# A change to a kernel

A Trainium2 kernel in Tile for eight cores. Each change is traced through the code before it is run; then its result is given, and at the end why.

## The inputs

From the reference program:

~~~python
kernel_name = 'mk_prb_d1_jaxref_r8_5c60a5'
~~~

The reference program's inputs, by name, type and shape, before any split over the cores:

~~~text
L0_attn_x: bfloat16 [16, 256, 128]
L0_attn_Wq: bfloat16 [128, 128]
L0_attn_bq: bfloat16 [128]
L0_attn_Wk: bfloat16 [128, 128]
L0_attn_bk: bfloat16 [128]
L0_attn_Wv: bfloat16 [128, 128]
L0_attn_bv: bfloat16 [128]
L0_attn_Wo: bfloat16 [128, 128]
L0_attn_bo: bfloat16 [128]
L0_attn_R: bfloat16 [8, 8]
L0_ffn_router_w: bfloat16 [8, 128]
L0_ffn_w1: bfloat16 [8, 512, 128]
L0_ffn_b1: bfloat16 [8, 512]
L0_ffn_w2: bfloat16 [8, 128, 512]
L0_ffn_b2: bfloat16 [8, 128]
~~~

## The kernel

This version passes the check below.

~~~python
import math
from concourse import bass, mybir
BF = mybir.dt.bfloat16
F32 = mybir.dt.float32
U32 = mybir.dt.uint32
AF = mybir.ActivationFunctionType
ALU = mybir.AluOpType
AX = mybir.AxisListType
ET = mybir.EngineType
E, NT, C = 8, 4, 128
MESH = ("core_a", "core_b", "hbm")
AG = "R p f -> S p R f"
def input_shard_spec():
    return {
        "L0_attn_x": (MESH, None, None),
        "L0_ffn_w1": (MESH, None, None),
        "L0_ffn_b1": (MESH, None),
        "L0_ffn_w2": (MESH, None, None),
    }
def kernel(tc, ins, outs):
    nc = tc.nc
    with tc.sbuf_pool(name="const", bufs=1) as cp, tc.sbuf_pool(name="work", bufs=1) as wp, \
            tc.sbuf_pool(name="hp", bufs=14) as hp, tc.sbuf_pool(name="tmpp", bufs=3) as tmpp, tc.tile_pool(name="dp", bufs=1, space=bass.MemoryType.DRAM) as dp, \
            tc.psum_pool(name="at", bufs=2) as atp, tc.psum_pool(name="hq", bufs=4) as hqp, \
            tc.psum_pool(name="yp", bufs=2) as yp:
        with tc.manual_schedule(engines={ET.PE, ET.Activation, ET.DVE, ET.Pool, ET.SP}):
            body(tc, nc, ins, outs, cp, wp, hp, tmpp, dp, atp, hqp, yp)
def body(tc, nc, ins, outs, cp, wp, hp, tmpp, dp, atp, hqp, yp):
    x = ins["L0_attn_x"]
    W = [ins["L0_attn_W" + s] for s in "qkvo"]
    bq, bk, bv, bo = (ins["L0_attn_b" + s] for s in "qkvo")
    R = ins["L0_attn_R"]
    rw = ins["L0_ffn_router_w"]
    w1, b1, w2, b2 = (ins["L0_ffn_" + s] for s in ("w1", "b1", "w2", "b2"))
    out = outs[0]
    D = C - 1
    nc.scalar.preload_act_table_set("natural_log_exp_and_others")
    x_sb = cp.tile([128, NT, C], BF, name="x_sb")
    w1n = cp.tile([128, 4, C], BF, name="w1n")
    w2n = cp.tile([128, 512], BF, name="w2n")
    wn = cp.tile([128, 4, C], BF, name="wn")
    b1n = cp.tile([128, 4], BF, name="b1n")
    rw_sb = cp.tile([E, C], BF, name="rw_sb")
    w1f = cp.tile([128, 4, C], BF, name="w1f")
    wf = cp.tile([128, 3, C], BF, name="wf")
    bG = cp.tile([128, C], BF, name="bG")
    rr = cp.tile([128, 8], BF, name="rr")
    nc.sync.dma_start(out=x_sb[:, 0:2, :], in_=x[0, :, :].rearrange("(p j) c -> p j c", j=2))
    nc.scalar.dma_start(out=w1n[:], in_=w1[0, :, :].rearrange("(p j) c -> p j c", j=4))
    nc.sync.dma_start(out=x_sb[:, 2:4, :], in_=x[1, :, :].rearrange("(j p) c -> p j c", j=2))
    nc.scalar.dma_start(out=wn[:, 0, :], in_=W[0][:, :])
    nc.sync.dma_start(out=wn[:, 2, :], in_=W[2][:, :])
    nc.scalar.dma_start(out=wn[:, 1, :], in_=W[1][:, :])
    nc.sync.dma_start(out=w2n[:], in_=w2[0, :, :])
    nc.scalar.dma_start(out=rr[:], in_=R[:, :].rearrange("(o d) m -> o d m", o=1).broadcast_to([16, 8, 8]))
    nc.sync.dma_start(out=rw_sb[:], in_=rw[:, :])
    nc.sync.dma_start(out=wn[:, 3, :], in_=W[3][:, :])
    ones = cp.tile([128, 128], BF, name="ones")
    nc.vector.memset(ones[:], 1.0)
    ident = cp.tile([128, 128], BF, name="ident")
    nc.gpsimd.affine_select(out=ident[:], in_=ones[:], compare_op=ALU.is_equal, fill=0.0, base=0, pattern=[[-1, 128]], channel_multiplier=1)
    nc.gpsimd.dma_start(out=b1n[:], in_=b1[0, :].rearrange("(p j) -> p j", j=4))
    bqkv = cp.tile([128, 3], BF, name="bqkv")
    for k, bb in enumerate((bq, bk, bv)):
        nc.gpsimd.dma_start(out=bqkv[:, k:k + 1], in_=bb[:].rearrange("(p o) -> p o", o=1))
    warm = cp.tile([128, 512], BF, name="warm")
    nc.vector.memset(warm[:], 1.0)
    eps = cp.tile([128, 1], F32, name="eps")
    nc.vector.memset(eps[:], 1e-5)
    eps8 = cp.tile([128, 1], F32, name="eps8")
    nc.vector.memset(eps8[:], 1e-8)
    xn = wp.tile([128, NT, C], BF, name="xn")
    nc.vector.memset(xn[:, :, D:C], 1.0)
    gateb = wp.tile([128, NT, C], BF, name="gateb")
    nc.vector.memset(gateb[:], 0.0)
    nc.vector.memset(gateb[:, :, 32:33], 1.0)
    nc.vector.memset(bG[:], 0.0)
    nc.sync.dma_start(out=bG[0:8, :], in_=b2[:, :])
    nc.sync.dma_start(out=bG[32:33, :], in_=bo[:].rearrange("(o c) -> o c", o=1))
    w1o = wp.tile([128, 512], BF, name="w1o")
    w2o = wp.tile([128, 512], BF, name="w2o")
    w1a = wp.tile([128, E, 512], BF, name="w1a")
    w2a = wp.tile([128, E, 512], BF, name="w2a")
    every0 = wp.tile([128, 8, 256], BF, name="every0")
    every2 = dp.tile([8, 128, 128], BF, name="every2")
    every3 = dp.tile([8, 128, 128], BF, name="every3")
    with tc.collective(replica_groups=[list(range(8))], shared_outs=[w1a[:], w2a[:], every0[:], every2[:], every3[:]], sems=5) as cc:
        bd = cp.tile([128, 16, 8], BF, name="bd")
        nc.gpsimd.affine_select(out=bd[:], in_=ones[:].rearrange("p (h m) -> p h m", m=8), compare_op=ALU.is_ge, fill=0.0, base=0, pattern=[[-8, 16], [0, 8]], channel_multiplier=1)
        nc.gpsimd.affine_select(out=bd[:], in_=bd[:], compare_op=ALU.is_ge, fill=0.0, base=7, pattern=[[8, 16], [0, 8]], channel_multiplier=-1)
        bdf = bd[:].rearrange("p h m -> p (h m)")
        bdneg = cp.tile([128, 128], BF, name="bdneg")
        nc.vector.tensor_scalar(bdneg[:], bdf, -0.5, None, ALU.mult)
        def warmup(n, cols=512):
            ps = atp.tile([128, 512], F32, name="wps", tag="at")
            for _ in range(n):
                nc.tensor.matmul(ps[:, 0:cols], lhsT=ones[:], rhs=warm[:, 0:cols], start=True, stop=True)
        warmup(4)
        def tr(ps, srcs, at=0):
            for i, s in enumerate(srcs):
                nc.tensor.transpose(ps[:, at + i * 128:at + (i + 1) * 128], s, ident[:])
        def tps(pool, tag):
            return pool.tile([128, 1024], BF, name="tps", tag=tag)
        xT = wp.tile([128, 512], BF, name="xT")
        xnT = wp.tile([128, 512], BF, name="xnT")
        psx = tps(hqp, "h")
        tr(psx, [x_sb[:, t, :] for t in range(NT)])
        st = wp.tile([128, NT, 6], F32, name="st")
        mv = wp.tile([128, NT, 2], F32, name="mv")
        rstd = wp.tile([128, NT, 1], F32, name="rstd")
        lnv = wp.tile([128, NT, 1], F32, name="lnv")
        warmup(3, 128)
        for t in range(2):
            nc.vector.bn_stats(st[:, t, :], x_sb[:, t, :])
        nc.vector.tensor_tensor(w1f[:, 0:2, 0:D], w1n[:, 0:2, D:C].broadcast_to([128, 2, D]), w1n[:, 0:2, 0:D], ALU.subtract)
        nc.vector.tensor_scalar(w1f[:, :, D:C], b1n[:].rearrange("p (j o) -> p j o", o=1), -1.0, None, ALU.mult)
        for j in (2, 3):
            nc.scalar.activation(w1f[:, j, 0:D], w1n[:, j, 0:D], AF.Identity, bias=w1n[:, j, D:C], scale=-1.0)
        ps1 = [tps(hqp, "h"), tps(hqp, "h")]
        for k in range(2):
            tr(ps1[k], [w1f[:, 2 * k + j, :] for j in range(2)])
            nc.scalar.copy(w1o[:, k * 256:(k + 1) * 256], ps1[k][:, 0:256])
        warmup(6, 128)
        for t in range(2, 4):
            nc.vector.bn_stats(st[:, t, :], x_sb[:, t, :])
        for t in range(NT):
            nc.vector.bn_aggr(mv[:, t, :], st[:, t, :])
        nc.scalar.activation(lnv[:], mv[:, :, 1:2], AF.Ln, bias=eps[:])
        nc.scalar.activation(rstd[:], lnv[:], AF.Exp, scale=-0.5)
        nc.scalar.copy(xT[:], psx[:, 0:512])
        def gather(k, dst, src, pat=AG):
            inc = cc.remote_dma_broadcast_einops(dst, src, remote_sem=cc.sems[k], repeat=pat)
            cc.wait_inc(cc.sems[k], inc, acquire=[dst])
        gather(0, w1a[:], w1o[:])
        nc.vector.tensor_tensor(wf[:, :, 0:D], wn[:, 0:3, 0:D], wn[:, 0:3, D:C].broadcast_to([128, 3, D]), ALU.subtract)
        nc.vector.tensor_copy(wf[:, :, D:C], bqkv[:].rearrange("p (k o) -> p k o", o=1))
        for t in range(NT):
            (nc.vector if t < 3 else nc.gpsimd).tensor_scalar(xn[:, t, 0:D], x_sb[:, t, 0:D], mv[:, t, 0:1], rstd[:, t, :], ALU.subtract, ALU.mult)
        bdr = cp.tile([128, 16, 8], BF, name="bdr")
        nc.gpsimd.tensor_mul(bdr[:], bd[:], rr[:].rearrange("p (o m) -> p o m", o=1).broadcast_to([128, 16, 8]))
        bdrf = bdr[:].rearrange("p h m -> p (h m)")
        wT = cp.tile([128, 520], BF, name="wT")
        ps5 = tps(atp, "at")
        nc.tensor.transpose(ps5[:, 512:520], rw_sb[:], ident[0:8, 0:8])
        tr(ps5, [wf[:, 1, :], wf[:, 0, :], wf[:, 2, :], wn[:, 3, :]])
        nc.scalar.copy(wT[:], ps5[:, 0:520])
        wkT, wqT, wvT, woT, rwT = (wT[:, a:b] for a, b in ((0, 128), (128, 256), (256, 384), (384, 512), (512, 520)))
        w2v = w2n[:].rearrange("c (p j) -> c j p", j=4)
        ps2 = tps(hqp, "h")
        tr(ps2, [w2v[:, j, :] for j in range(4)])
        nc.scalar.copy(w2o[:], ps2[:, 0:512])
        gather(1, w2a[:], w2o[:])
        isq = 1.0 / math.sqrt(8.0)
        wR = cp.tile([128, 2, 128], BF, name="wR")
        wrp = hqp.tile([128, 512], F32, name="wrp", tag="h")
        ps4 = tps(atp, "at")
        warmup(8, 128)
        for t in range(2):
            tr(ps4, [xn[:, t, :]], t * 128)
        nc.vector.tensor_copy(xnT[:, 0:256], ps4[:, 0:256])
        for k in range(2):
            nc.tensor.matmul(wrp[:, k * 128:(k + 1) * 128], lhsT=wf[:, k, :], rhs=bdrf, start=True, stop=True)
        ps4 = tps(hqp, "h")
        for t in range(2, 4):
            tr(ps4, [xn[:, t, :]], t * 128)
        nc.vector.tensor_copy(xnT[:, 256:512], ps4[:, 256:512])
        nc.vector.tensor_scalar(wR[:].rearrange("p a b -> p (a b)"), wrp[:, 0:256], isq, None, ALU.mult)
        lgs = wp.tile([128, NT + 1, E], F32, name="lgs")
        lg = hqp.tile([128, 512], F32, name="lg", tag="h")
        for t in range(NT):
            nc.tensor.matmul(lg[:, t * 8:t * 8 + 8], lhsT=xT[:, t * 128:(t + 1) * 128], rhs=rwT, start=True, stop=True)
        nc.tensor.matmul(lg[:, 32:40], lhsT=ones[:], rhs=rwT, start=True, stop=True)
        nc.vector.tensor_copy(lgs[:].rearrange("p t e -> p (t e)"), lg[:, 0:40])
        def square(nm, wt):
            ps = atp.tile([128, 512], F32, name="ps" + nm, tag="at")
            nc.tensor.matmul(ps[:], lhsT=wt, rhs=xnT[:], start=True, stop=True)
            t2 = wp.tile([128, 512], BF, name="t2" + nm)
            nc.scalar.activation(t2[:], ps[:], AF.Square, scale=isq)
            return t2
        t2k = square("k", wkT)
        t2q = square("q", wqT)
        vv = wp.tile([128, NT, C], BF, name="vv")
        vps = hqp.tile([128, 512], F32, name="vps", tag="h")
        for t in range(NT):
            sl = slice(t * 128, (t + 1) * 128)
            nc.tensor.matmul(vps[:, sl], lhsT=xnT[:, sl], rhs=wvT, start=True, stop=True)
        nc.vector.tensor_copy(vv[:].rearrange("p t c -> p (t c)"), vps[:])
        bc = [128, NT, E]
        lo = wp.tile([128, NT, E], F32, name="lo")
        nc.gpsimd.tensor_tensor(lo[:], lgs[:, NT:NT + 1, :].broadcast_to(bc), mv[:, :, 0:1].broadcast_to(bc), ALU.mult)
        nc.gpsimd.tensor_tensor(lo[:], lgs[:, 0:NT, :], lo[:], ALU.subtract)
        nc.gpsimd.tensor_tensor(lo[:], lo[:], rstd[:].broadcast_to(bc), ALU.mult)
        iota8 = cp.tile([128, NT, 2, E], U32, name="iota8")
        nc.gpsimd.iota(iota8[:].rearrange("p t k e -> p (t k) e"), pattern=[[0, 2 * NT], [1, E]], base=0, channel_multiplier=0)
        ak = atp.tile([128, 512], F32, name="ak", tag="at")
        for t in range(NT):
            sl = slice(t * 128, (t + 1) * 128)
            nc.tensor.matmul(ak[:, sl], lhsT=xnT[:, sl], rhs=wR[:, 1, :], start=True, stop=False)
            nc.tensor.matmul(ak[:, sl], lhsT=t2k[:, sl], rhs=bdneg[:], start=False, stop=True)
        kp = wp.tile([128, 512], BF, name="kp")
        nc.scalar.activation(kp[:], ak[:], AF.Exp)
        aq = atp.tile([128, 512], F32, name="aq", tag="at")
        nc.tensor.matmul(aq[:], lhsT=wR[:, 0, :], rhs=xnT[:], start=True, stop=False)
        nc.tensor.matmul(aq[:], lhsT=bdneg[:], rhs=t2q[:], start=False, stop=True)
        qp = wp.tile([128, 512], BF, name="qp")
        nc.scalar.activation(qp[:], aq[:], AF.Exp)
        top = wp.tile([128, NT, 8], F32, name="top")
        tix = wp.tile([128, NT, 8], U32, name="tix")
        for t in range(NT):
            nc.vector.max(top[:, t, :], lo[:, t, :])
        for t in range(NT):
            nc.vector.max_index(tix[:, t, :], top[:, t, :], lo[:, t, :])
        pe_ = wp.tile([128, NT, E], F32, name="pe_")
        nc.gpsimd.tensor_tensor(pe_[:], lo[:], top[:, :, 0:1].broadcast_to(bc), ALU.subtract)
        nc.scalar.activation(pe_[:], pe_[:], AF.Exp)
        msk2 = wp.tile([128, NT, 2, E], F32, name="msk2")
        nc.vector.tensor_tensor(msk2[:], iota8[:], tix[:, :, 0:2].rearrange("p t (k o) -> p t k o", o=1).broadcast_to([128, NT, 2, E]), ALU.is_equal)
        msk = wp.tile([128, NT, E], F32, name="msk")
        nc.gpsimd.tensor_tensor(msk[:], msk2[:, :, 0, :], msk2[:, :, 1, :], ALU.add)
        hs, ys = {}, {}
        gate = wp.tile([128, NT, E], F32, name="gate")
        acc = wp.tile([128, NT, C], F32, name="acc")
        mine = wp.tile([128, NT, C], BF, name="mine")
        def hunit(e, t, eng):
            ps = hqp.tile([128, 512], F32, name="hps", tag="h")
            for j in range(4):
                js = slice(j * 128, (j + 1) * 128)
                nc.tensor.matmul(ps[:, js], lhsT=w1a[:, e, js], rhs=xnT[:, t * 128:(t + 1) * 128], start=True, stop=True)
            h = hp.tile([128, 512], BF, name="h", tag="hs")
            if eng == "s":
                nc.scalar.activation(h[:], ps[:], AF.Relu, scale=-1.0)
            else:
                nc.vector.tensor_scalar(h[:], ps[:], -1.0, 0.0, ALU.mult, ALU.max)
            hs[e, t] = h
        units = [(e, t) for e in range(E) for t in (0, 1)] + [(e, 2) for e in range(E)] + [(e, 3) for e in range(E)]
        state = {"h": 0, "y": 0}
        def h_next(eng=None):
            i = state["h"]
            state["h"] += 1
            e, t = units[i]
            hunit(e, t, eng or ("v" if i % 8 in ((2, 5, 7) if i < 16 else (2, 5)) else "s"))
        def y_next():
            i = state["y"]
            state["y"] += 1
            e, t = units[i]
            single = i >= 16
            g, k = divmod(i, 4)
            if single:
                g, k = i, 0
            if k == 0:
                ys[g] = (atp if single and i % 2 else yp).tile([128, 4, C], F32, name="y", tag="at" if single and i % 2 else "y")
            y, h = ys[g], hs[e, t]
            for j in range(4):
                js = slice(j * 128, (j + 1) * 128)
                nc.tensor.matmul(y[:, k, :], lhsT=h[:, js], rhs=w2a[:, e, js], start=(j == 0), stop=(j == 3))
            if single:
                dst = mine if e == E - 1 else acc
                nc.vector.scalar_tensor_tensor(dst[:, t, :], y[:, k, :], gate[:, t, e:e + 1], acc[:, t, :], ALU.mult, ALU.add)
            elif k == 3:
                tmp = tmpp.tile([128, 4, C], BF, name="tmp", tag="tmp")
                if True:
                    gb = gate[:, 0:2, e - 1:e + 1].rearrange("p t e -> p e t").rearrange("p e (t o) -> p e t o", o=1).broadcast_to([128, 2, 2, C])
                    nc.vector.tensor_tensor(tmp[:].rearrange("p (e t) c -> p e t c", e=2), y[:].rearrange("p (e t) c -> p e t c", e=2), gb, ALU.mult)
                    nc.gpsimd.tensor_tensor(acc[:, 0:2, :], acc[:, 0:2, :], tmp[:, 0:2, :], ALU.add)
                    dst = mine if e == E - 1 else acc
                    nc.gpsimd.tensor_tensor(dst[:, 0:2, :], acc[:, 0:2, :], tmp[:, 2:4, :], ALU.add)
            tail = out[:, :, :].rearrange("(r b) (h p) c -> b h r (p c)", b=2, h=2)
            if i == 15:
                gather(2, every0[:], mine[:, 0:2, :].rearrange("p t c -> p (t c)"))
                nc.sync.dma_start(out=out[:, :, :].rearrange("(r b) (p j) c -> b p r (j c)", b=2, j=2)[0], in_=every0[:])
            elif i == 23:
                gather(3, every2[:], mine[:, 2, :], "R p f -> S R p f")
                nc.sync.dma_start(out=tail[1, 0], in_=every2[:].rearrange("r p c -> r (p c)"))
            elif i == 31:
                gather(4, every3[:], mine[:, 3, :], "R p f -> S R p f")
                nc.sync.dma_start(out=tail[1, 1], in_=every3[:].rearrange("r p c -> r (p c)"))
        kvps = hqp.tile([128, 512], F32, name="kvps", tag="h")
        for b in range(2):
            for j in range(2):
                t = b * 2 + j
                nc.tensor.matmul(kvps[:, b * 128:(b + 1) * 128], lhsT=kp[:, t * 128:(t + 1) * 128], rhs=vv[:, t, :], start=(j == 0), stop=(j == 1))
        kvb = wp.tile([128, 2, 128], BF, name="kvb")
        nc.vector.tensor_mul(kvb[:], kvps[:, 0:256].rearrange("p (b f) -> p b f", b=2), bdf.rearrange("p (o f) -> p o f", o=1).broadcast_to([128, 2, 128]))
        h_next("v")
        zps = atp.tile([128, 512], F32, name="zps", tag="at")
        nc.tensor.matmul(zps[:], lhsT=bdf, rhs=qp[:], start=True, stop=True)
        z = wp.tile([128, 512], F32, name="z")
        nc.scalar.activation(z[:], zps[:], AF.Ln, bias=eps8[:])
        nc.scalar.activation(z[:], z[:], AF.Exp, scale=-1.0)
        ssum = wp.tile([128, NT], F32, name="ssum")
        den = wp.tile([128, NT, 1], F32, name="den")
        denf = den[:].rearrange("p t o -> p (t o)")
        pm = wp.tile([128, NT, E], F32, name="pm")
        nc.gpsimd.tensor_tensor(pm[:], pe_[:], msk[:], ALU.mult)
        h_next("v")
        ops = atp.tile([128, 512], F32, name="ops", tag="at")
        for b in range(2):
            nc.tensor.matmul(ops[:, b * 256:(b + 1) * 256], lhsT=kvb[:, b, :], rhs=qp[:, b * 256:(b + 1) * 256], start=True, stop=True)
        nc.vector.reduce_sum(ssum[:], pe_[:], AX.X)
        nc.vector.reduce_sum(denf, pm[:], AX.X)
        nc.vector.scalar_tensor_tensor(denf, ssum[:], 1e-9, denf, ALU.mult, ALU.add)
        nc.vector.reciprocal(den[:], den[:])
        nc.gpsimd.tensor_tensor(gate[:], pm[:], den[:].broadcast_to(bc), ALU.mult)
        nc.gpsimd.tensor_copy(gateb[:, :, 0:8], gate[:])
        h_next("s")
        h_next("s")
        oT = wp.tile([128, 512], BF, name="oT")
        nc.vector.tensor_mul(oT[:], ops[:], z[:])
        h_next("s")
        G = wp.tile([128, 512], BF, name="G")
        ps6 = tps(atp, "at")
        tr(ps6, [gateb[:, t, :] for t in range(NT)])
        nc.scalar.copy(G[:], ps6[:, 0:512])
        h_next("s")
        y_next()
        h_next("s")
        y_next()
        base = atp.tile([128, 512], F32, name="base", tag="at")
        for t in range(NT):
            sl = slice(t * 128, (t + 1) * 128)
            nc.tensor.matmul(base[:, sl], lhsT=G[:, sl], rhs=bG[:], start=True, stop=False)
            nc.tensor.matmul(base[:, sl], lhsT=oT[:, sl], rhs=woT, start=False, stop=True)
        nc.vector.tensor_tensor(acc[:], base[:].rearrange("p (t c) -> p t c", t=NT), x_sb[:], ALU.add)
        while state["y"] < 32:
            if state["h"] < 32:
                h_next()
            if state["h"] - state["y"] > 4 or state["h"] == 32:
                y_next()
                if state["h"] - state["y"] > 5:
                    y_next()
~~~

## The check

Each version is built for the chip and then run in the instruction-level simulator with its race detector on. The run must end, and the outputs must be finite and agree with the reference within bounds. A version can fail by a data race, a semaphore race, a deadlock, NaN or inf, wrong values, a read of memory that it has not written, or a refusal by the build. The simulator fills memory that was never written with NaN and refuses most reads of bytes that still belong to an earlier tile. Tile gives a tile its slot at its first write; tiles of one tag take their slots in the order in which the code first writes them, while other ready work may be reordered; a deadlock over slots is found when the kernel is built.

## Change 1, to the kernel above

~~~diff
--- before.py
+++ after.py
@@ -1,5 +1,5 @@
 import math
-from concourse import bass, mybir
+from concourse import mybir
 BF = mybir.dt.bfloat16
 F32 = mybir.dt.float32
 U32 = mybir.dt.uint32
@@ -20,12 +20,12 @@
 def kernel(tc, ins, outs):
     nc = tc.nc
     with tc.sbuf_pool(name="const", bufs=1) as cp, tc.sbuf_pool(name="work", bufs=1) as wp, \
-            tc.sbuf_pool(name="hp", bufs=14) as hp, tc.sbuf_pool(name="tmpp", bufs=3) as tmpp, tc.tile_pool(name="dp", bufs=1, space=bass.MemoryType.DRAM) as dp, \
+            tc.sbuf_pool(name="hp", bufs=14) as hp, \
             tc.psum_pool(name="at", bufs=2) as atp, tc.psum_pool(name="hq", bufs=4) as hqp, \
             tc.psum_pool(name="yp", bufs=2) as yp:
         with tc.manual_schedule(engines={ET.PE, ET.Activation, ET.DVE, ET.Pool, ET.SP}):
-            body(tc, nc, ins, outs, cp, wp, hp, tmpp, dp, atp, hqp, yp)
-def body(tc, nc, ins, outs, cp, wp, hp, tmpp, dp, atp, hqp, yp):
+            body(tc, nc, ins, outs, cp, wp, hp, atp, hqp, yp)
+def body(tc, nc, ins, outs, cp, wp, hp, atp, hqp, yp):
     x = ins["L0_attn_x"]
     W = [ins["L0_attn_W" + s] for s in "qkvo"]
     bq, bk, bv, bo = (ins["L0_attn_b" + s] for s in "qkvo")
@@ -59,10 +59,6 @@
     nc.vector.memset(ones[:], 1.0)
     ident = cp.tile([128, 128], BF, name="ident")
     nc.gpsimd.affine_select(out=ident[:], in_=ones[:], compare_op=ALU.is_equal, fill=0.0, base=0, pattern=[[-1, 128]], channel_multiplier=1)
-    nc.gpsimd.dma_start(out=b1n[:], in_=b1[0, :].rearrange("(p j) -> p j", j=4))
-    bqkv = cp.tile([128, 3], BF, name="bqkv")
-    for k, bb in enumerate((bq, bk, bv)):
-        nc.gpsimd.dma_start(out=bqkv[:, k:k + 1], in_=bb[:].rearrange("(p o) -> p o", o=1))
     warm = cp.tile([128, 512], BF, name="warm")
     nc.vector.memset(warm[:], 1.0)
     eps = cp.tile([128, 1], F32, name="eps")
@@ -82,15 +78,17 @@
     w1a = wp.tile([128, E, 512], BF, name="w1a")
     w2a = wp.tile([128, E, 512], BF, name="w2a")
     every0 = wp.tile([128, 8, 256], BF, name="every0")
-    every2 = dp.tile([8, 128, 128], BF, name="every2")
-    every3 = dp.tile([8, 128, 128], BF, name="every3")
+    every2 = wp.tile([64, 8, 256], BF, name="every2")
+    every3 = wp.tile([64, 8, 256], BF, name="every3")
     with tc.collective(replica_groups=[list(range(8))], shared_outs=[w1a[:], w2a[:], every0[:], every2[:], every3[:]], sems=5) as cc:
+        nc.gpsimd.dma_start(out=b1n[:], in_=b1[0, :].rearrange("(p j) -> p j", j=4))
+        bqkv = cp.tile([128, 3], BF, name="bqkv")
+        for k, bb in enumerate((bq, bk, bv)):
+            nc.gpsimd.dma_start(out=bqkv[:, k:k + 1], in_=bb[:].rearrange("(p o) -> p o", o=1))
         bd = cp.tile([128, 16, 8], BF, name="bd")
         nc.gpsimd.affine_select(out=bd[:], in_=ones[:].rearrange("p (h m) -> p h m", m=8), compare_op=ALU.is_ge, fill=0.0, base=0, pattern=[[-8, 16], [0, 8]], channel_multiplier=1)
         nc.gpsimd.affine_select(out=bd[:], in_=bd[:], compare_op=ALU.is_ge, fill=0.0, base=7, pattern=[[8, 16], [0, 8]], channel_multiplier=-1)
         bdf = bd[:].rearrange("p h m -> p (h m)")
-        bdneg = cp.tile([128, 128], BF, name="bdneg")
-        nc.vector.tensor_scalar(bdneg[:], bdf, -0.5, None, ALU.mult)
         def warmup(n, cols=512):
             ps = atp.tile([128, 512], F32, name="wps", tag="at")
             for _ in range(n):
@@ -129,7 +127,7 @@
         nc.scalar.activation(rstd[:], lnv[:], AF.Exp, scale=-0.5)
         nc.scalar.copy(xT[:], psx[:, 0:512])
         def gather(k, dst, src, pat=AG):
-            inc = cc.remote_dma_broadcast_einops(dst, src, remote_sem=cc.sems[k], repeat=pat)
+            inc = cc.remote_dma_broadcast_einops(dst, src, remote_sem=cc.sems[k], repeat=pat, **({} if pat is AG else {"sizes": {"j": 2}}))
             cc.wait_inc(cc.sems[k], inc, acquire=[dst])
         gather(0, w1a[:], w1o[:])
         nc.vector.tensor_tensor(wf[:, :, 0:D], wn[:, 0:3, 0:D], wn[:, 0:3, D:C].broadcast_to([128, 3, D]), ALU.subtract)
@@ -164,6 +162,8 @@
         for t in range(2, 4):
             tr(ps4, [xn[:, t, :]], t * 128)
         nc.vector.tensor_copy(xnT[:, 256:512], ps4[:, 256:512])
+        bdneg = cp.tile([128, 128], BF, name="bdneg")
+        nc.vector.tensor_scalar(bdneg[:], bdf, -0.5, None, ALU.mult)
         nc.vector.tensor_scalar(wR[:].rearrange("p a b -> p (a b)"), wrp[:, 0:256], isq, None, ALU.mult)
         lgs = wp.tile([128, NT + 1, E], F32, name="lgs")
         lg = hqp.tile([128, 512], F32, name="lg", tag="h")
@@ -217,7 +217,7 @@
         nc.vector.tensor_tensor(msk2[:], iota8[:], tix[:, :, 0:2].rearrange("p t (k o) -> p t k o", o=1).broadcast_to([128, NT, 2, E]), ALU.is_equal)
         msk = wp.tile([128, NT, E], F32, name="msk")
         nc.gpsimd.tensor_tensor(msk[:], msk2[:, :, 0, :], msk2[:, :, 1, :], ALU.add)
-        hs, ys = {}, {}
+        hs = {}
         gate = wp.tile([128, NT, E], F32, name="gate")
         acc = wp.tile([128, NT, C], F32, name="acc")
         mine = wp.tile([128, NT, C], BF, name="mine")
@@ -238,42 +238,28 @@
             i = state["h"]
             state["h"] += 1
             e, t = units[i]
-            hunit(e, t, eng or ("v" if i % 8 in ((2, 5, 7) if i < 16 else (2, 5)) else "s"))
+            hunit(e, t, eng or ("v" if i % 4 == 2 else "s"))
         def y_next():
             i = state["y"]
             state["y"] += 1
             e, t = units[i]
-            single = i >= 16
-            g, k = divmod(i, 4)
-            if single:
-                g, k = i, 0
-            if k == 0:
-                ys[g] = (atp if single and i % 2 else yp).tile([128, 4, C], F32, name="y", tag="at" if single and i % 2 else "y")
-            y, h = ys[g], hs[e, t]
+            y = (atp if i % 2 else yp).tile([128, C], F32, name="y", tag="at" if i % 2 else "y")
+            h = hs[e, t]
             for j in range(4):
                 js = slice(j * 128, (j + 1) * 128)
-                nc.tensor.matmul(y[:, k, :], lhsT=h[:, js], rhs=w2a[:, e, js], start=(j == 0), stop=(j == 3))
-            if single:
-                dst = mine if e == E - 1 else acc
-                nc.vector.scalar_tensor_tensor(dst[:, t, :], y[:, k, :], gate[:, t, e:e + 1], acc[:, t, :], ALU.mult, ALU.add)
-            elif k == 3:
-                tmp = tmpp.tile([128, 4, C], BF, name="tmp", tag="tmp")
-                if True:
-                    gb = gate[:, 0:2, e - 1:e + 1].rearrange("p t e -> p e t").rearrange("p e (t o) -> p e t o", o=1).broadcast_to([128, 2, 2, C])
-                    nc.vector.tensor_tensor(tmp[:].rearrange("p (e t) c -> p e t c", e=2), y[:].rearrange("p (e t) c -> p e t c", e=2), gb, ALU.mult)
-                    nc.gpsimd.tensor_tensor(acc[:, 0:2, :], acc[:, 0:2, :], tmp[:, 0:2, :], ALU.add)
-                    dst = mine if e == E - 1 else acc
-                    nc.gpsimd.tensor_tensor(dst[:, 0:2, :], acc[:, 0:2, :], tmp[:, 2:4, :], ALU.add)
-            tail = out[:, :, :].rearrange("(r b) (h p) c -> b h r (p c)", b=2, h=2)
+                nc.tensor.matmul(y[:], lhsT=h[:, js], rhs=w2a[:, e, js], start=(j == 0), stop=(j == 3))
+            dst = mine if e == E - 1 else acc
+            nc.vector.scalar_tensor_tensor(dst[:, t, :], y[:], gate[:, t, e:e + 1], acc[:, t, :], ALU.mult, ALU.add)
+            tail = out[:, :, :].rearrange("(r b) (h p j) c -> b h p r (j c)", b=2, h=2, j=2)
             if i == 15:
                 gather(2, every0[:], mine[:, 0:2, :].rearrange("p t c -> p (t c)"))
                 nc.sync.dma_start(out=out[:, :, :].rearrange("(r b) (p j) c -> b p r (j c)", b=2, j=2)[0], in_=every0[:])
             elif i == 23:
-                gather(3, every2[:], mine[:, 2, :], "R p f -> S R p f")
-                nc.sync.dma_start(out=tail[1, 0], in_=every2[:].rearrange("r p c -> r (p c)"))
+                gather(3, every2[:], mine[:, 2, :], "R (p j) f -> S p R (j f)")
+                nc.sync.dma_start(out=tail[1, 0], in_=every2[:])
             elif i == 31:
-                gather(4, every3[:], mine[:, 3, :], "R p f -> S R p f")
-                nc.sync.dma_start(out=tail[1, 1], in_=every3[:].rearrange("r p c -> r (p c)"))
+                gather(4, every3[:], mine[:, 3, :], "R (p j) f -> S p R (j f)")
+                nc.sync.dma_start(out=tail[1, 1], in_=every3[:])
         kvps = hqp.tile([128, 512], F32, name="kvps", tag="h")
         for b in range(2):
             for j in range(2):
~~~

### Trace

1. The diff, in order.
 - Import and pools: `bass`, `dp` and `tmpp` go, as do the matching arguments of `body`.
 - The four Pool DMAs for `b1n` and `bqkv` move inside `with tc.collective`.
 - `every2` and `every3` change from DRAM `[8, 128, 128]` to SBUF `[64, 8, 256]`.
 - `bdneg` and its DVE `tensor_scalar` move to after the second `xnT` copy.
 - `gather` passes `sizes={"j": 2}` for any pattern other than `AG`.
 - `ys` is removed. The engine rule in `h_next` becomes `i % 4 == 2`.
 - `y_next`: one PSUM tile `[128, C]` per unit, from tag "y" for even i and tag "at" for odd i. Every unit now accumulates at once with `scalar_tensor_tensor`, and the four-unit group with `tmp` is gone.
 - `tail` gets a `p j` split, and the gathers and stores at i = 23 and 31 use the new layout.

2. Names. `bass` was used only in `bass.MemoryType.DRAM`, `dp` only for `every2` and `every3`, `tmpp` only for `tmp`, and `ys` only in `y_next`. All those uses are gone. The new signature and call have the same arguments in the same order, so no name is left dangling.

3. Moved loads. `b1n` is first read by `nc.vector.tensor_scalar(w1f[:, :, D:C], b1n[:]...)`, after the DMA in the new text. `bqkv` is first read by `nc.vector.tensor_copy(wf[:, :, D:C], bqkv[:]...)`, later still. The tiles carry the dependencies, so both reads follow their writers.

4. Moved `bdneg`. Its source `bd` is written by the two `affine_select` lines at the start of the collective. Its first reader is the second matmul of the `ak` loop, `rhs=bdneg[:]`, which the code writes after the new place. The DVE instructions ahead of it need the `xn` transposes and nothing made from `bdneg`, so no cycle forms.

5. The new gathers. `mine[:, 2, :]` is 128 × 128. With j = 2, `R (p j) f -> S p R (j f)` gives p = 64 and j f = 256, which is the `[64, 8, 256]` of `every2`. Tile t = 2 was loaded by `x[1, :, :].rearrange("(j p) c -> p j c", j=2)`, so its row q is token q and t = 3 holds token 128 + q. In `tail`, `(h p j)` makes token h*128 + 2p + j, and row 2p + j lands at partition p, columns j*128 onward. Batch is 2r + 1 for b = 1. The indices agree.

6. Does the source of that gather step partitions in a non-leading dim? Written as p, j, f, the j dim of `mine` steps one partition, and the Trainium skill's page on DMA warns that such an SBUF-side pattern mis-addresses. In p, j order, however, the source rows are consecutive and can be given as one leading dim of 128. Which form `remote_dma_broadcast_einops` emits is not printed. This stays open and is not used for a verdict.

7. Space. SBUF gains 2 × 8 × 256 × 2 = 8192 bytes per partition and loses 3 × 1024 for `tmp`. The large tiles are `w1a` and `w2a` at 8 KiB each, 14 KiB of `hs` and 4 KiB of `every0`, far below 208 KiB. PSUM remains 2 + 4 + 2 = 8 banks, because a `[128, C]` F32 tile of 512 bytes pads to one bank.

8. Slots of "at", bufs 2. From the attention part the order of first writes is `zps`, `ops`, `ps6`, y of i = 1, `base`.
 - `ps6` takes the slot of `zps`, freed by the Ln into `z`.
 - y1 takes the slot of `ops`, freed by `nc.vector.tensor_mul(oT[:], ops[:], z[:])`.
 - `base` takes the slot of `ps6`, freed by the copy into `G`.
 Each releaser stands before the waiter and depends on nothing after it. Does y3 wait in a ring? It takes the slot of y1, released by the DVE accumulate of i = 1, whose inputs are y1, `gate` and `acc`. No slot cycle is seen.

9. `hs` with 14 slots. Before the loop there are seven `h_next` calls and two `y_next` calls. First trip: h = 8, y = 2, difference 6, so i = 2 runs, then the difference is 5 and the inner test fails. A middle trip adds one h and one y. At the end h is 32 and y drains. About six h tiles are live at most, so 14 slots suffice. The new engine rule only shifts work between ScalarE and VectorE, both able to read PSUM.

10. The accumulate, first trip. Before the change i = 0 had g, k = 0, 0 and i = 1 had 0, 1. Neither satisfies `single` or `k == 3`, so those calls issued only matmuls; the first use of `acc` was at i = 3. Now each call runs `nc.vector.scalar_tensor_tensor(dst[:, t, :], y[:], gate[:, t, e:e + 1], acc[:, t, :], ALU.mult, ALU.add)`. For i = 0, `units[0]` is (0, 0), so `dst` is `acc` and the instruction reads `acc[:, 0, :]`. For i = 1 it is (0, 1) and `acc[:, 1, :]` is read.

11. Who writes `acc` before that? The tile call `acc = wp.tile([128, NT, C], F32, name="acc")` writes nothing. The only initial write is `nc.vector.tensor_tensor(acc[:], base[:]..., x_sb[:], ALU.add)`. The unchanged end of `body` has this order: `h_next("s")`, `y_next()`, `h_next("s")`, `y_next()`, then `base`, its matmuls and that write. Both early `y_next()` calls therefore precede the initialisation. DVE is in `tc.manual_schedule`, and in any case the full write of `acc` in program order comes after the read and overwrites its bytes, so no permitted order puts it first.

12. Consequence. `acc[:, 0, :]` is read with no writer at all, on every schedule. Were the read allowed, the sum would hold the NaN fill, and the later `tensor_tensor` would replace both slices by base + x. Expert 0's share for t = 0 and 1 would then be lost: finite but wrong. The unwritten read comes first.

13. Other operands of that instruction: y is in PSUM with `acc` in SBUF, so one PSUM tensor input, which VectorE allows. `gate` is written by Pool before the first `y_next()`. For the last trips, i = 15 is (7, 1) and i = 14 is (7, 0), both to `mine` before the gather; i = 23 is (7, 2) and i = 31 is (7, 3). These are ordered correctly.

14. Weighing: the read of `acc` at i = 0 is certain and comes before any wrong sum could reach the output. The gather's source form is only an open point, and arises later in execution. Were the build or the NaN monitor to report the same defect, the label could shift, but the defect itself is a read of never-written memory. The forecast is a failure by the read of unwritten `acc`.

Verdict before the run: it reads memory that it has not written, or goes out of bounds (chance of passing: 3 in 100).

### Result

The version read memory that it had not written, or went out of bounds.

~~~text
concourse.bass_interp.WorkerFailure: Worker process crashed during simulation: 1 (exit code 1), 2 (exit code 1), 3 (exit code 1), 4 (exit code 1), 5 (exit code 1), 6 (exit code 1), 7 (exit code 1)
Worker 1 raised RuntimeError: Attempt to read data for sbuf tensor acc_334 (id: 56) accessed memory that's uninitialized
(The other workers' errors are in this exception's `raised`, and on stderr.)
~~~

## Trying a fix

Steps 10 to 12 found this fault. `acc_334` (id: 56) of Worker 1's line is the tile `acc`, read by `scalar_tensor_tensor` in the two `y_next()` calls before the `base` sum. The loss of the four-unit group set it off. The sum must precede both calls.

~~~diff
--- before.py
+++ after.py
@@ -299,7 +299,5 @@
         nc.scalar.copy(G[:], ps6[:, 0:512])
         h_next("s")
-        y_next()
-        h_next("s")
-        y_next()
+        h_next("s")
         base = atp.tile([128, 512], F32, name="base", tag="at")
         for t in range(NT):
@@ -308,4 +306,6 @@
             nc.tensor.matmul(base[:, sl], lhsT=oT[:, sl], rhs=woT, start=False, stop=True)
         nc.vector.tensor_tensor(acc[:], base[:].rearrange("p (t c) -> p t c", t=NT), x_sb[:], ALU.add)
+        y_next()
+        y_next()
         while state["y"] < 32:
             if state["h"] < 32:
~~~

Every accumulate now follows the full write of `acc`, and the loop still starts with h = 7 and y = 2. In tag "at", `base` takes the slot of `ops`, y1 that of `ps6` and y3 that of `base`; each release precedes its waiter. No space is added. The main risk is a fault that the first one hid in the new gathers at i = 23 and 31, whose lowered source form is not printed, though their indices agree. Chance of passing: 87 in 100.

The patched version passed the check.

The run confirms that with both `y_next()` calls behind the full write of `acc` the version passes; the patched version was not run on a chip. The patch cures the fault and keeps all of the change. It gives up the early place of the y matmuls of i = 0 and 1, which stood ahead of the `base` matmuls. The new gathers, the risk that the forecast named, passed the check too.

## Why change 1 failed

The deciding rule comes from the code's order: a tile call writes nothing, so an accumulate may stand only after the accumulator's initial write. In the first kernel the same two calls were protected by grouping: i = 0 and 1 issued only matmuls. By the code, a chip would be harmed too, since the later full write replaces both slices and drops expert 0's share for t = 0 and 1 (not run).

The trace in hindsight. Steps 10 and 11 decided it, and what they say of the early reads holds. One clause of step 10 is loose: in the first kernel i = 3 made the first read of `acc`, but its first use was the write from `base`, which stands ahead of that read. The counts recompute: seven `h_next` and two `y_next` calls before the loop, difference 6 then 5 on the first trip, 8192 bytes gained and 3 × 1024 lost. Step 6 rested on the unprinted form that `remote_dma_broadcast_einops` emits and stayed open; the patched version keeps those gathers, so the check accepts them, though that shows nothing about a chip. The patched version also keeps the moved loads, the moved `bdneg` and the SBUF `every2` and `every3` of steps 3, 4, 5 and 7. The order of first writes in step 8 changes with the patch: `base` now comes before the y of i = 1. The lost sum of step 12 was not run.

To carry over. When a grouped accumulation is changed to accumulate on every call, check each call placed ahead of the accumulator's first full write: calls that formerly issued only matmuls now read it.
